# A change to a kernel

A Trainium2 kernel in raw Bass. Each change is traced through the code before it is run; then its result is given, and at the end why.

## The inputs

From the reference program:

~~~python
kernel_name = 'mk_recurrent_d1_jaxref_r8_177ea9'
~~~

The reference program's inputs, by name, type and shape:

~~~text
L0_attn_x: float32 [8, 256, 128]
L0_attn_W_u: float32 [128, 128]
L0_attn_b_u: float32 [128]
L0_attn_W_g: float32 [128, 128]
L0_attn_b_g: float32 [128]
L0_attn_A: float32 [128, 128]
L0_attn_Bm: float32 [128, 128]
L0_attn_Cm: float32 [128, 128]
L0_attn_D: float32 [128]
L0_ffn_Wqkv: float32 [6, 128, 3072]
L0_ffn_q_scale: float32 [6, 64]
L0_ffn_k_scale: float32 [6, 64]
L0_ffn_Wo: float32 [6, 1024, 128]
L0_ffn_ln_g: float32 [6, 128]
L0_ffn_ln_b: float32 [6, 128]
L0_ffn_W1: float32 [6, 128, 682]
L0_ffn_b1: float32 [6, 682]
L0_ffn_W2: float32 [6, 341, 128]
L0_ffn_b2: float32 [6, 128]
~~~

## The kernel

This version passes the check below.

~~~python
from contextlib import ExitStack
import numpy as np
import concourse.bass as bass
from concourse import mybir
F32 = mybir.dt.float32
BF16 = mybir.dt.bfloat16
I32 = mybir.dt.int32
ALU = mybir.AluOpType
ACT = mybir.ActivationFunctionType
AX_X = mybir.AxisListType.X
P = 128
B, N, D = 8, 256, 128
DEPTH, HEADS, DH, WINDOW = 6, 16, 64, 32
INNER = HEADS * DH
FF = int(D * 4 * 2 / 3)
FCH = [(c * P, min(P, FF - c * P)) for c in range(-(-FF // P))]
NCH = len(FCH)
QK_SCALE = 8.0
STEPS = DEPTH * B
SLOTS = 8
UNITS = STEPS * SLOTS
HP = HEADS // 2
QB = N // 64
KW = 96
PAD = WINDOW
NT = N // P
T = B * N
TILES = T // P
L_SCALE, L_TR = 4, 4
L_S = L_TR + 5
L_EXP, L_RS, L_NORM, L_PT, L_PV = L_S + 1, L_S + 2, L_S + 2, L_S + 3, L_S + 4
L_V = L_PV - SLOTS
F_WO = L_PV + SLOTS
F_MID, F_MEAN, F_CENT, F_VAR, F_STD, F_W1, F_GEL, F_W2, F_END = (F_WO + i for i in (1, 2, 2, 3, 4, 5, 6, 7, 8))
RSQRT_SEED = float(0x5F1FFFF9)
LEAD = 4
NEWTON = ((0.703952253, 0.703952253 * 2.38924456), (0.5, 1.5))
C_ID, C_MASK, C_TAB = 0, P, P + QB * KW
C_ALL = C_TAB + 4 * NT * DH
R_G, R_B, R_B1A, R_B1G, R_B2 = 0, 1, 2, 2 + NCH, 2 + 2 * NCH
R_ALL = 3 + 2 * NCH
def live(unit, count):
    return 0 <= unit < count if isinstance(unit, int) else True
def unit(s, par, v, lag):
    back = (v - lag) // SLOTS
    return s * SLOTS + v - lag, (v - lag) % SLOTS, s + back, (par + back) % 2
def batch(s, par, v, lag):
    back = (v - lag) // SLOTS
    here = (v - lag) % SLOTS == 0 and live(s + back, STEPS)
    return (s + back if here else None), (par + back) % 2
def wait(eng, sem, count):
    if not isinstance(count, int) or count > 0:
        eng.wait_ge(sem, count)
def all_steps(eng, step):
    for s in range(LEAD):
        step(s, s % 2)
    with eng.Fori(LEAD // 2, STEPS // 2) as j:
        step(2 * j, 0)
        step(2 * j + 1, 1)
    for s in range(STEPS, STEPS + LEAD):
        step(s, s % 2)
def gated_mix_kernel(nc, x, rec_w, rec_b, wqkv, wo, w1, w2, params, qk_scales, consts, out):
    with ExitStack() as ctx:
        def sb(name, shape, dt=F32):
            return ctx.enter_context(nc.sbuf_tensor(name, shape, dt))
        def sem(name):
            return ctx.enter_context(nc.semaphore(name))
        cst = sb("cst", [P, C_ALL])
        ident = cst[:, C_ID:C_ID + P]
        ident_bf = sb("ident_bf", [P, P], BF16)
        mask_bf = sb("mask_bf", [P, QB * KW], BF16)
        mean_w = sb("mean_w", [P, P])
        scales = sb("scales", [P, 4, DEPTH, DH])
        wqkv_sb = sb("wqkv_sb", [P, 3 * INNER])
        wo_sb = sb("wo_sb", [P, HP, D])
        w1_sb = sb("w1_sb", [P, 2 * FF])
        w2_sb = sb("w2_sb", [P, NCH, D])
        prm = sb("prm", [P, R_ALL])
        xT = sb("xT", [P, B, N])
        yT = sb("yT", [P, B, N])
        xw = sb("xw", [P, 2, PAD + N])
        table = sb("table", [P, 2, 2, NT, DH])
        sq = sb("sq", [P, 2, 512])
        t1 = sb("t1", [P, 8, 512])
        t2 = sb("t2", [P, 2, 512])
        ss = sb("ss", [P, 2, 4, 8])
        rn = sb("rn", [P, 2, 4, 8])
        nwt = sb("nwt", [P, 4, 8])
        QT = sb("QT", [P, 2, HP, QB, 2, 64])
        KT = sb("KT", [P, 2, HP, PAD + N])
        V = sb("V", [P, 2, QB, INNER])
        nmx = sb("nmx", [P, 2, QB])
        sm = sb("sm", [P, 4, QB])
        rs = sb("rs", [P, 4, QB])
        E = sb("E", [P, 4, QB, KW])
        PT = sb("PT", [KW, 2, QB, P])
        OT = sb("OT", [P, 2, HP, N])
        xm = sb("xm", [P, 2, N])
        xs = sb("xs", [P, N])
        xc = sb("xc", [P, N])
        xq = sb("xq", [P, N])
        std = sb("std", [P, N])
        rstd = sb("rstd", [P, N])
        xr = sb("xr", [P, N])
        xn = sb("xn", [P, N])
        gel = sb("gel", [P, NCH, N])
        hid = sb("hid", [P, NCH, N])
        x_tok = V[:, 0, 0:2, :].rearrange("p a b -> p (a b)").rearrange("p (t d) -> p t d", d=D)
        o_tok = V[:, 0, 2:4, :].rearrange("p a b -> p (a b)").rearrange("p (t d) -> p t d", d=D)
        U = V[:, 1, 0:2, :].rearrange("p a b -> p (a b)")
        G = V[:, 1, 2:4, :].rearrange("p a b -> p (a b)")
        Z = U.rearrange("p (b n) -> p b n", b=B)
        rw = sb("rw", [P, 6, P])
        rb = sb("rb", [P, 3])
        powA = sb("powA", [P, 2, 2, P])
        stats = sb("stats", [P, TILES, 6])
        mv = sb("mv", [P, TILES, 2])
        rst = sb("rst", [P, TILES])
        eps = sb("eps", [P, 1])
        def bank(name):
            return ctx.enter_context(nc.psum_tensor(name, [P, 512], F32))
        S_ps = [bank("S0"), bank("S1")]
        PT_ps = bank("PTb")
        O_ps = bank("Ob")
        F_ps = [bank("F0"), bank("F1")]
        QK_ps = bank("QKb")
        VT_ps = bank("VTb")
        banks = [S_ps[0], S_ps[1], PT_ps, O_ps, F_ps[0], F_ps[1], QK_ps, VT_ps]
        in_x, in_rec, in_cst, in_scl = sem("in_x"), sem("in_rec"), sem("in_cst"), sem("in_scl")
        in_wqk, in_wv, in_wo, in_ffn = sem("in_wqk"), sem("in_wv"), sem("in_wo"), sem("in_ffn")
        set_pool, set_dve = sem("set_pool"), sem("set_dve")
        st_done, mv_done, sd_done, ln_done, lnT_ready, xT_done = (
            sem("st_done"), sem("mv_done"), sem("sd_done"), sem("ln_done"), sem("lnT_ready"), sem("xT_done"))
        rec_mm, rec_act, u_done, uB_ready, Z_done, pow_ready, pow_done, yT_done = (
            sem("rec_mm"), sem("rec_act"), sem("u_done"), sem("uB_ready"), sem("Z_done"), sem("pow_ready"),
            sem("pow_done"), sem("yT_done"))
        scan_ready = sem("scan_ready")
        x_staged, tab_done = sem("x_staged"), sem("tab_done")
        qk_ready, sq_done, t12_done, ss_done = sem("qk_ready"), sem("sq_done"), sem("t12_done"), sem("ss_done")
        add_done, nw_seq, qk_norm = sem("add_done"), sem("nw_seq"), sem("qk_norm")
        tr_ready, tr_evac, v_ready, v_evac = sem("tr_ready"), sem("tr_evac"), sem("v_ready"), sem("v_evac")
        s_ready, max_done, exp_done = sem("s_ready"), sem("max_done"), sem("exp_done")
        rs_done, p_norm = sem("rs_done"), sem("p_norm")
        pt_ready, pt_evac, o_ready, o_evac = sem("pt_ready"), sem("pt_evac"), sem("o_ready"), sem("o_evac")
        ff_ready, mid_done, xs_done, cent_done, xq_done = (
            sem("ff_ready"), sem("mid_done"), sem("xs_done"), sem("cent_done"), sem("xq_done"))
        std_done, rstd_done, xr_done, xn_done, gel_done, hid_done, ff_final = (
            sem("std_done"), sem("rstd_done"), sem("xr_done"), sem("xn_done"), sem("gel_done"), sem("hid_done"),
            sem("ff_final"))
        g_done, prod_done, oT_ready, o_done, stored = (
            sem("g_done"), sem("prod_done"), sem("oT_ready"), sem("o_done"), sem("stored"))
        in_x2 = sem("in_x2")
        FF_USES = 4 + NCH
        K_WO, K_MEAN, K_VAR, K_W1, K_W2 = 0, 1, 2, 3, 3 + NCH
        NW_OPS = 2 + 3 * len(NEWTON)
        block = ctx.enter_context(nc.Block())
        @block.sync
        def _(sp):
            sp.dma_start(x_tok, x.rearrange("b (t p) d -> p (b t) d", p=P)).then_inc(in_x, 16)
            sp.dma_start(cst[:, :], consts).then_inc(in_cst, 16)
            sp.dma_start(rw[:, :, :], rec_w).then_inc(in_rec, 16)
            sp.dma_start(rb[:, :], rec_b).then_inc(in_rec, 16)
            sp.dma_start(wqkv_sb[:, 0:2 * INNER], wqkv[0, :, 0:2 * INNER]).then_inc(in_wqk, 16)
            sp.dma_start(wqkv_sb[:, 2 * INNER:], wqkv[0, :, 2 * INNER:]).then_inc(in_wv, 16)
            sp.dma_start(scales[:, :, :, :], qk_scales).then_inc(in_scl, 16)
            sp.dma_start(wo_sb[:, :, :], wo[0]).then_inc(in_wo, 16)
            sp.dma_start(w1_sb[:, :], w1[0]).then_inc(in_ffn, 16)
            sp.dma_start(w2_sb[:, :, :], w2[0]).then_inc(in_ffn, 16)
            sp.dma_start(prm[:, :], params[0]).then_inc(in_ffn, 16)
            with sp.Fori(1, DEPTH) as l:
                w_l = wqkv[bass.ds(l, 1)].rearrange("o p n -> (o p) n")
                sp.wait_ge(qk_ready, l * (B * SLOTS))
                sp.dma_start(wqkv_sb[:, 0:2 * INNER], w_l[:, 0:2 * INNER]).then_inc(in_wqk, 16)
                sp.wait_ge(v_ready, l * (B * SLOTS))
                sp.dma_start(wqkv_sb[:, 2 * INNER:], w_l[:, 2 * INNER:]).then_inc(in_wv, 16)
                sp.wait_ge(ff_ready, l * (B * FF_USES) - (FF_USES - 1))
                sp.dma_start(wo_sb[:, :, :], wo[bass.ds(l, 1)].rearrange("o p h n -> (o p) h n")).then_inc(in_wo, 16)
                sp.wait_ge(ff_final, l * B)
                sp.dma_start(w1_sb[:, :], w1[bass.ds(l, 1)].rearrange("o p n -> (o p) n")).then_inc(in_ffn, 16)
                sp.dma_start(w2_sb[:, :, :], w2[bass.ds(l, 1)].rearrange("o p c n -> (o p) c n")).then_inc(in_ffn, 16)
                sp.dma_start(prm[:, :], params[bass.ds(l, 1)].rearrange("o p n -> (o p) n")).then_inc(in_ffn, 16)
            sp.wait_ge(o_ready, UNITS)
            sp.dma_start(x_tok, x.rearrange("b (t p) d -> p (b t) d", p=P)).then_inc(in_x2, 16)
            for c in range(4):
                sp.wait_ge(o_done, c + 1)
                sp.dma_start(out[2 * c:2 * c + 2].rearrange("b (t p) d -> p (b t) d", p=P),
                             o_tok[:, 4 * c:4 * c + 4, :]).then_inc(stored, 16)
            sp.wait_ge(stored, 64)
        @block.tensor
        def _(pe):
            pe.wait_ge(in_cst, 16)
            pe.wait_ge(in_rec, 32)
            for t in range(TILES):
                pe.wait_ge(ln_done, t + 1)
                mm = pe.transpose(banks[t // 4][:, (t % 4) * P:(t % 4 + 1) * P], x_tok[:, t, :], ident)
                if t % 4 == 3:
                    mm.then_inc(lnT_ready, 1)
            xf = xT[:, :, :].rearrange("p b n -> p (b n)")
            Zf = U
            for c in range(4):
                pe.wait_ge(xT_done, c + 1)
                for k in range(2):
                    pe.matmul(banks[4 * k + c][:, :], rw[:, k, :], xf[:, 512 * c:512 * (c + 1)],
                              start=True, stop=True).then_inc(rec_mm, 1)
            for c in range(4):
                pe.wait_ge(u_done, c + 1)
                pe.matmul(banks[c][:, :], rw[:, 4, :], G[:, 512 * c:512 * (c + 1)],
                          start=True, stop=True).then_inc(uB_ready, 1)
            k, r = 1, 0
            while k < N:
                at, a_ = (rw[:, 3, :], rw[:, 2, :]) if r == 0 else (powA[:, r % 2, 0, :], powA[:, r % 2, 1, :])
                if r:
                    pe.wait_ge(pow_done, r)
                for c in range(4):
                    pe.wait_ge(Z_done, 4 * r + c + 1)
                    pe.matmul(banks[c][:, 0:2 * (N - k)].rearrange("p (b n) -> p b n", b=2), at,
                              Z[:, 2 * c:2 * c + 2, 0:N - k], start=True, stop=True).then_inc(scan_ready, 1)
                if 2 * k < N:
                    pe.matmul(banks[4 + r % 2][:, 0:P], a_, at, start=True, stop=True)
                    pe.matmul(banks[4 + r % 2][:, P:2 * P], at, a_, start=True, stop=True).then_inc(pow_ready, 1)
                k, r = 2 * k, r + 1
            for c in range(4):
                pe.wait_ge(Z_done, 4 * r + c + 1)
                pe.matmul(banks[4 + c][:, :], rw[:, 5, :], Zf[:, 512 * c:512 * (c + 1)],
                          start=True, stop=True).then_inc(scan_ready, 1)
            pe.wait_ge(yT_done, 4)
            pe.wait_ge(set_pool, 5)
            pe.wait_ge(set_dve, 4)
            def ff_use(s_par_of_f, use):
                return F_ps[(s_par_of_f + use) % 2]
            def step(s, par):
                for v in range(SLOTS):
                    g = s * SLOTS + v
                    if live(g, UNITS):
                        if v == 0:
                            if par == 0:
                                wait(pe, in_wqk, (s // B + 1) * 16)
                            wait(pe, x_staged, 2 * (s + 1))
                        wait(pe, t12_done, 2 * g)
                        half, tile, kind = v // 4, (v // 2) % 2, v % 2
                        pe.matmul(QK_ps[:, :], xw[:, par, PAD + P * tile:PAD + P * (tile + 1)],
                                  wqkv_sb[:, kind * INNER + 512 * half:kind * INNER + 512 * (half + 1)],
                                  start=True, stop=True).then_inc(qk_ready, 1)
                    a, hp, st, pr = unit(s, par, v, L_S)
                    if live(a, UNITS):
                        if hp % 4 == 0:
                            wait(pe, tr_evac, 2 * (st * SLOTS + 4 * (hp // 4 + 1)))
                        wait(pe, exp_done, QB * (a - 1))
                        for m in range(QB):
                            pe.matmul(S_ps[hp % 2][:, KW * m:KW * (m + 1)],
                                      QT[:, pr, hp, m, :, :].rearrange("p h q -> p (h q)"),
                                      KT[:, pr, hp, 64 * m:64 * m + KW],
                                      start=(m == 0), stop=False, skip_group_check=True)
                        pe.matmul(S_ps[hp % 2][:, 0:QB * KW], ident_bf[:, :], mask_bf[:, :], start=False, stop=True,
                                  skip_group_check=True).then_inc(s_ready, 1)
                    u, vv, st, pr = unit(s, par, v, L_V)
                    if live(u, UNITS):
                        if vv == 0 and pr == 0:
                            wait(pe, in_wv, (st // B + 1) * 16)
                        wait(pe, v_evac, u)
                        wait(pe, tr_evac, 2 * (g - L_TR))
                        m, half = vv // 2, vv % 2
                        pe.matmul(VT_ps[0:KW, :], xw[:, pr, 64 * m:64 * m + KW],
                                  wqkv_sb[:, 2 * INNER + 512 * half:2 * INNER + 512 * (half + 1)],
                                  start=True, stop=True).then_inc(v_ready, 1)
                    f, pr = batch(s, par, v, F_MEAN)
                    if f is not None:
                        wait(pe, xs_done, 2 * (f + 1))
                        pe.matmul(ff_use(pr, K_MEAN)[:, 0:N], mean_w[:, :], xs[:, :],
                                  start=True, stop=True).then_inc(ff_ready, 1)
                    f, pr = batch(s, par, v, F_VAR)
                    if f is not None:
                        wait(pe, xq_done, f + 1)
                        wait(pe, mid_done, f + 1)
                        pe.matmul(ff_use(pr, K_VAR)[:, 0:N], mean_w[:, :], xq[:, :],
                                  start=True, stop=True).then_inc(ff_ready, 1)
                    f, pr = batch(s, par, v, F_GEL)
                    if f is not None:
                        ff_w1(f, pr, [2])
                    a, hp, st, pr = unit(s, par, v, L_PT)
                    if live(a, UNITS):
                        wait(pe, p_norm, a + 1)
                        wait(pe, pt_evac, a)
                        for m in range(QB):
                            mm = pe.transpose(PT_ps[0:KW, P * m:P * (m + 1)], E[:, hp % 4, m, :], ident)
                        mm.then_inc(pt_ready, 1)
                    a, hp, st, pr = unit(s, par, v, L_PV)
                    if live(a, UNITS):
                        if hp == 0:
                            wait(pe, v_evac, (st + 1) * SLOTS)
                        wait(pe, pt_evac, a + 1)
                        wait(pe, o_evac, a)
                        for m in range(QB):
                            for h in range(2):
                                mm = pe.matmul(O_ps[64 * h:64 * h + 64, 64 * m:64 * m + 64],
                                               V[0:KW, pr, m, (2 * hp + h) * DH:(2 * hp + h + 1) * DH],
                                               PT[:, hp % 2, m, 64 * h:64 * h + 64], start=True, stop=True)
                        mm.then_inc(o_ready, 1)
                    u, vv, st, pr = unit(s, par, v, L_TR)
                    if live(u, UNITS):
                        wait(pe, qk_norm, u + 1)
                        if live(g - L_V, UNITS):
                            wait(pe, v_evac, g - L_V + 1)
                        wait(pe, tr_evac, 2 * u)
                        for i in range(4):
                            mm = pe.transpose(VT_ps[:, P * i:P * (i + 1)], t1[:, vv, P * i:P * (i + 1)], ident)
                        mm.then_inc(tr_ready, 1)
                    f, pr = batch(s, par, v, F_WO)
                    if f is not None:
                        if pr == 0:
                            wait(pe, in_wo, (f // B + 1) * 16)
                        wait(pe, o_evac, (f + 1) * SLOTS)
                        for h in range(HP):
                            mm = pe.matmul(ff_use(pr, K_WO)[:, 0:N], wo_sb[:, h, :], OT[:, pr, h, :],
                                           start=(h == 0), stop=(h == HP - 1))
                        mm.then_inc(ff_ready, 1)
                    f, pr = batch(s, par, v, F_W1)
                    if f is not None:
                        if pr == 0:
                            wait(pe, in_ffn, (f // B + 1) * 48)
                        wait(pe, xn_done, f + 1)
                        ff_w1(f, pr, [0, 1])
                    f, pr = batch(s, par, v, F_W2)
                    if f is not None:
                        wait(pe, hid_done, (f + 1) * NCH)
                        for r_ in range(NCH):
                            mm = pe.matmul(ff_use(pr, K_W2)[:, 0:N], w2_sb[:, r_, :], hid[:, r_, :],
                                           start=(r_ == 0), stop=(r_ == NCH - 1))
                        mm.then_inc(ff_ready, 1)
            def ff_w1(f, par, chunks):
                for r_ in chunks:
                    c0, w = FCH[r_]
                    fb = ff_use(par, K_W1 + r_)
                    if r_ == 0:
                        wait(pe, cent_done, f + 1)
                    if r_ == 1:
                        wait(pe, std_done, f + 1)
                    if r_ == 2:
                        wait(pe, hid_done, f * NCH + 1)
                    pe.matmul(fb[0:w, 0:N], w1_sb[:, c0:c0 + w], xn[:, :], start=True, stop=True)
                    pe.matmul(fb[0:w, N:2 * N], w1_sb[:, FF + c0:FF + c0 + w], xn[:, :],
                              start=True, stop=True).then_inc(ff_ready, 1)
            all_steps(pe, step)
            for c in range(4):
                pe.wait_ge(prod_done, c + 1)
                for i in range(4):
                    mm = pe.transpose(banks[c][:, P * i:P * (i + 1)], yT[:, 2 * c + i // 2, (i % 2) * P:(i % 2 + 1) * P],
                                      ident)
                mm.then_inc(oT_ready, 1)
        @block.scalar
        def _(act):
            act.wait_ge(set_dve, 4)
            act.wait_ge(mv_done, TILES)
            act.activation(rst[:, :], mv[:, :, 1], ACT.Sqrt, bias=eps[:, 0:1]).then_inc(sd_done, 1)
            xf = xT[:, :, :].rearrange("p b n -> p (b n)")
            for c in range(4):
                act.wait_ge(lnT_ready, c + 1)
                act.copy(xf[:, 512 * c:512 * (c + 1)], banks[c][:, :]).then_inc(xT_done, 1)
            act.wait_ge(in_rec, 32)
            for c in range(4):
                act.wait_ge(rec_mm, 2 * c + 1)
                act.activation(U[:, 512 * c:512 * (c + 1)], banks[c][:, :], ACT.Gelu,
                               bias=rb[:, 0:1]).then_inc(rec_act, 1)
            for c in range(4):
                act.wait_ge(rec_mm, 2 * c + 2)
                act.activation(G[:, 512 * c:512 * (c + 1)], banks[4 + c][:, :], ACT.Sigmoid,
                               bias=rb[:, 1:2]).then_inc(rec_act, 1)
            def stage(s, par):
                b = s % B
                src = xT[:, b, :] if isinstance(s, int) else xT[:, bass.ds(b, 1), :].rearrange("p o n -> p (o n)")
                act.copy(xw[0:64, par, PAD:PAD + N], src[0:64, :]).then_inc(x_staged, 1)
                act.copy(xw[64:P, par, PAD + 1:PAD + N], src[64:P, 0:N - 1]).then_inc(x_staged, 1)
            act.wait_ge(xT_done, 4)
            act.wait_ge(yT_done, 4)
            act.wait_ge(set_pool, 5)
            stage(0, 0)
            def step(s, par):
                for v in range(SLOTS):
                    g = s * SLOTS + v
                    f, pr = batch(s, par, v, F_STD)
                    if f is not None:
                        wait(act, ff_ready, f * FF_USES + K_VAR + 1)
                        act.activation(std[:, :], F_ps[(pr + K_VAR) % 2][:, 0:N], ACT.Sqrt,
                                       bias=eps[:, 0:1]).then_inc(std_done, 1)
                    f, pr = batch(s, par, v, F_GEL)
                    if f is not None:
                        gelus(f, pr, [0, 1])
                    f, pr = batch(s, par, v, F_VAR)
                    if f is not None:
                        wait(act, cent_done, f + 1)
                        act.activation(xq[:, :], xc[:, :], ACT.Square).then_inc(xq_done, 1)
                    if live(g, UNITS):
                        wait(act, qk_ready, g + 1)
                        wait(act, ss_done, g - 1)
                        act.activation(sq[:, v % 2, :], QK_ps[:, :], ACT.Square).then_inc(sq_done, 1)
                    f, pr = batch(s, par, v, F_GEL)
                    if f is not None:
                        gelus(f, pr, [2])
                    a, hp, st, pr = unit(s, par, v, L_EXP)
                    if live(a, UNITS):
                        wait(act, max_done, a + 1)
                        wait(act, pt_ready, a - 3)
                        for m in range(QB):
                            act.activation(E[:, hp % 4, m, :], S_ps[hp % 2][:, KW * m:KW * (m + 1)], ACT.Exp,
                                           bias=nmx[:, hp % 2, m:m + 1], accum_out=sm[:, hp % 4, m:m + 1])\
                               .then_inc(exp_done, 1)
                    a, hp, st, pr = unit(s, par, v, L_PT)
                    if live(a, UNITS):
                        wait(act, pt_ready, a + 1)
                        wait(act, o_ready, a - 1)
                        act.copy(PT[:, hp % 2, :, :], PT_ps[0:KW, :].rearrange("p (m q) -> p m q", m=QB))\
                           .then_inc(pt_evac, 1)
                    a, hp, st, pr = unit(s, par, v, L_PV)
                    if live(a, UNITS):
                        wait(act, o_ready, a + 1)
                        act.copy(OT[:, pr, hp, :], O_ps[:, 0:N]).then_inc(o_evac, 1)
                    u, vv, st, pr = unit(s, par, v, L_TR)
                    if live(u, UNITS):
                        half, tile, kind = vv // 4, (vv // 2) % 2, vv % 2
                        wait(act, tr_ready, u + 1)
                        if vv % 4 == 0:
                            wait(act, s_ready, (st - 2) * SLOTS + 4 * (half + 1))
                        if kind == 0:
                            for h in range(2):
                                act.copy(QT[64 * h:64 * h + 64, pr, 4 * half:4 * half + 4, 2 * tile:2 * tile + 2, h, :],
                                         VT_ps[64 * h:64 * h + 64, :].rearrange("p (i m q) -> p i m q", i=4, m=2))\
                                   .then_inc(tr_evac, 1)
                        else:
                            act.copy(KT[:, pr, 4 * half:4 * half + 4, PAD + P * tile:PAD + P * (tile + 1)],
                                     VT_ps[:, :].rearrange("p (i q) -> p i q", i=4)).then_inc(tr_evac, 2)
                    f, pr = batch(s, par, v, F_MID)
                    if f is not None:
                        wait(act, mid_done, f + 1)
                        act.copy(xs[0:64, :], xm[0:64, pr, :]).then_inc(xs_done, 1)
                        act.copy(xs[64:P, 1:N], xm[64:P, pr, 0:N - 1]).then_inc(xs_done, 1)
                    if v == 6 and live(s + 1, STEPS):
                        wait(act, qk_ready, s * SLOTS)
                        wait(act, v_ready, s * SLOTS)
                        stage(s + 1, 1 - par)
            def gelus(f, par, chunks):
                for r_ in chunks:
                    w = FCH[r_][1]
                    wait(act, ff_ready, f * FF_USES + K_W1 + r_ + 1)
                    act.activation(gel[0:w, r_, :], F_ps[(par + K_W1 + r_) % 2][0:w, N:2 * N], ACT.Gelu,
                                   bias=prm[0:w, R_B1G + r_:R_B1G + r_ + 1]).then_inc(gel_done, 1)
            all_steps(act, step)
            for c in range(4):
                act.wait_ge(ff_final, STEPS - 6 + 2 * c)
                act.activation(xT[:, 2 * c:2 * c + 2, :], xT[:, 2 * c:2 * c + 2, :], ACT.Silu).then_inc(g_done, 1)
        @block.vector
        def _(dve):
            dve.memset(eps[:, :], 1e-5).then_inc(set_dve, 1)
            dve.memset(mean_w[:, :], 1.0 / D).then_inc(set_dve, 1)
            dve.wait_ge(in_cst, 16)
            dve.tensor_copy(ident_bf[:, :], ident).then_inc(set_dve, 1)
            dve.tensor_copy(mask_bf[:, :], cst[:, C_MASK:C_MASK + QB * KW]).then_inc(set_dve, 1)
            dve.wait_ge(in_x, 16)
            for t in range(TILES):
                dve.bn_stats(stats[:, t, :], x_tok[:, t, :]).then_inc(st_done, 1)
            for t in range(TILES):
                dve.wait_ge(st_done, t + 1)
                dve.bn_aggr(mv[:, t, :], stats[:, t, :]).then_inc(mv_done, 1)
            dve.wait_ge(sd_done, 1)
            dve.reciprocal(rst[:, :], rst[:, :]).then_inc(sd_done, 1)
            dve.wait_ge(sd_done, 2)
            dve.wait_ge(mv_done, TILES)
            for t in range(TILES):
                dve.tensor_scalar(x_tok[:, t, :], x_tok[:, t, :], mv[:, t, 0:1], rst[:, t:t + 1],
                                  ALU.subtract, ALU.mult).then_inc(ln_done, 1)
            for c in range(4):
                dve.wait_ge(rec_act, 4 + c + 1)
                dve.tensor_tensor(G[:, 512 * c:512 * (c + 1)], U[:, 512 * c:512 * (c + 1)],
                                  G[:, 512 * c:512 * (c + 1)], ALU.mult).then_inc(u_done, 1)
            for c in range(4):
                dve.wait_ge(uB_ready, c + 1)
                dve.wait_ge(u_done, 4)
                dve.tensor_copy(U[:, 512 * c:512 * (c + 1)], banks[c][:, :]).then_inc(Z_done, 1)
            k, r = 1, 0
            while k < N:
                if 2 * k < N:
                    pass
                for c in range(4):
                    dve.wait_ge(scan_ready, 4 * r + c + 1)
                    dve.wait_ge(Z_done, 4 * r + c + 1)
                    zc = Z[:, 2 * c:2 * c + 2, k:N]
                    dve.tensor_tensor(zc, zc, banks[c][:, 0:2 * (N - k)].rearrange("p (b n) -> p b n", b=2),
                                      ALU.add).then_inc(Z_done, 1)
                if 2 * k < N:
                    dve.wait_ge(pow_ready, r + 1)
                    dve.tensor_copy(powA[:, (r + 1) % 2, :, :].rearrange("p a n -> p (a n)"),
                                    banks[4 + r % 2][:, 0:2 * P]).then_inc(pow_done, 1)
                k, r = 2 * k, r + 1
            yf = yT[:, :, :].rearrange("p b n -> p (b n)")
            for c in range(4):
                dve.wait_ge(scan_ready, 4 * r + c + 1)
                dve.tensor_scalar(yf[:, 512 * c:512 * (c + 1)], banks[4 + c][:, :], rb[:, 2:3], None,
                                  ALU.add).then_inc(yT_done, 1)
            dve.wait_ge(in_scl, 16)
            def step(s, par):
                if par == 0 and live(s, STEPS):
                    l = s // B
                    for kind in range(2):
                        for cs in range(2):
                            base = cst[:, C_TAB + (2 * kind + cs) * NT * DH:C_TAB + (2 * kind + cs + 1) * NT * DH]\
                                .rearrange("p (t d) -> p t d", t=NT)
                            scl = scales[:, 2 * kind + cs, bass.ds(l, 1), :] if not isinstance(s, int) else \
                                scales[:, 2 * kind + cs, l:l + 1, :]
                            dve.tensor_tensor(table[:, kind, cs, :, :], base, scl.to_broadcast([P, NT, DH]),
                                              ALU.mult).then_inc(tab_done, 1)
                for v in range(SLOTS):
                    g = s * SLOTS + v
                    f, pr = batch(s, par, v, F_GEL)
                    if f is not None:
                        hidden(f, pr, [0, 1])
                    f, pr = batch(s, par, v, F_END)
                    if f is not None:
                        finish(f, pr)
                    f, pr = batch(s, par, v, F_MID)
                    if f is not None:
                        b = f % B
                        xb = xT[:, b, :] if isinstance(f, int) else \
                            xT[:, bass.ds(b, 1), :].rearrange("p o n -> p (o n)")
                        wait(dve, ff_ready, f * FF_USES + K_WO + 1)
                        dve.tensor_tensor(xm[:, pr, :], F_ps[(pr + K_WO) % 2][:, 0:N], xb, ALU.add)\
                           .then_inc(mid_done, 1)
                    a, hp, st, pr = unit(s, par, v, L_RS)
                    if live(a, UNITS):
                        wait(dve, exp_done, (a + 1) * QB)
                        wait(dve, p_norm, a - 3)
                        dve.reciprocal(rs[:, hp % 4, :], sm[:, hp % 4, :]).then_inc(rs_done, 1)
                    if live(g, UNITS):
                        half, tile, kind = v // 4, (v // 2) % 2, v % 2
                        if v == 0 and par == 0:
                            wait(dve, tab_done, 4 * (s // 2 + 1))
                        q8 = QK_ps[:, :].rearrange("p (h c d) -> p h c d", h=8, c=2)
                        tab = table[:, kind, :, tile, :].rearrange("p a (c d) -> p a c d", c=2)
                        wait(dve, sq_done, g + 1)
                        wait(dve, tr_ready, g - 7)
                        dve.tensor_tensor(t1[:, v, :].rearrange("p (h d) -> p h d", h=8),
                                          QK_ps[:, :].rearrange("p (h d) -> p h d", h=8),
                                          table[:, kind, 0, tile, :].unsqueeze(1).to_broadcast([P, 8, DH]),
                                          ALU.mult).then_inc(t12_done, 1)
                        wait(dve, add_done, g - 1)
                        dve.tensor_tensor(t2[:, v % 2, :].rearrange("p (h c d) -> p h c d", h=8, c=2),
                                          q8[:, :, ::-1, :],
                                          tab[:, 1].unsqueeze(1).to_broadcast([P, 8, 2, DH // 2]),
                                          ALU.mult).then_inc(t12_done, 1)
                        dve.tensor_reduce(ss[:, half, v % 4, :],
                                          sq[:, v % 2, :].rearrange("p (h d) -> p h d", h=8), AX_X, ALU.add)\
                           .then_inc(ss_done, 1)
                    a, hp, st, pr = unit(s, par, v, L_S)
                    if live(a, UNITS):
                        wait(dve, s_ready, a + 1)
                        wait(dve, exp_done, QB * (a - 1))
                        Sv = S_ps[hp % 2][:, 0:QB * KW].rearrange("p (m k) -> p m k", m=QB)
                        dve.tensor_reduce(nmx[:, hp % 2, :], Sv, AX_X, ALU.max, negate=True).then_inc(max_done, 1)
                    u, vv, st, pr = unit(s, par, v, L_V)
                    if live(u, UNITS):
                        wait(dve, v_ready, u + 1)
                        if vv == 0:
                            wait(dve, o_ready, (st - 1) * SLOTS)
                        dve.tensor_copy(V[0:KW, pr, vv // 2, 512 * (vv % 2):512 * (vv % 2 + 1)],
                                        VT_ps[0:KW, :]).then_inc(v_evac, 1)
                    if v % 4 == 3 and live(g, UNITS):
                        half = v // 4
                        seq = (s * 2 + half) * NW_OPS
                        x_, y_ = ss[:, half, :, :], rn[:, half, :, :]
                        wait(dve, ss_done, g + 1)
                        dve.tensor_scalar(x_, x_, 1e-24, None, ALU.max).then_inc(nw_seq, 1)
                        wait(dve, nw_seq, seq + 1)
                        wait(dve, qk_norm, g - 7)
                        dve.tensor_scalar(y_.bitcast(I32), x_.bitcast(I32), -0.5, RSQRT_SEED,
                                          ALU.mult, ALU.add).then_inc(nw_seq, 1)
                        for n, (factor, const) in enumerate(NEWTON):
                            wait(dve, nw_seq, seq + 3 * n + 2)
                            dve.scalar_tensor_tensor(out=nwt[:, :, :], in0=y_, scalar=factor, in1=y_, op0=ALU.mult,
                                                     op1=ALU.mult).then_inc(nw_seq, 1)
                            wait(dve, nw_seq, seq + 3 * n + 3)
                            dve.tensor_tensor(nwt[:, :, :], nwt[:, :, :], x_, ALU.mult).then_inc(nw_seq, 1)
                            wait(dve, nw_seq, seq + 3 * n + 4)
                            dve.scalar_tensor_tensor(out=y_, in0=nwt[:, :, :], scalar=const, in1=y_, op0=ALU.subtract,
                                                     op1=ALU.mult).then_inc(nw_seq, 1)
                    f, pr = batch(s, par, v, F_CENT)
                    if f is not None:
                        wait(dve, ff_ready, f * FF_USES + K_MEAN + 1)
                        wait(dve, xs_done, 2 * (f + 1))
                        dve.tensor_tensor(xc[:, :], xs[:, :], F_ps[(pr + K_MEAN) % 2][:, 0:N], ALU.subtract)\
                           .then_inc(cent_done, 1)
                    f, pr = batch(s, par, v, F_STD)
                    if f is not None:
                        wait(dve, std_done, f + 1)
                        dve.reciprocal(rstd[:, :], std[:, :]).then_inc(rstd_done, 1)
                        wait(dve, rstd_done, f + 1)
                        dve.tensor_tensor(xr[:, :], xc[:, :], rstd[:, :], ALU.mult).then_inc(xr_done, 1)
                        if pr == 0:
                            wait(dve, in_ffn, (f // B + 1) * 48)
                        wait(dve, xr_done, f + 1)
                        dve.tensor_scalar(xn[:, :], xr[:, :], prm[:, R_G:R_G + 1], prm[:, R_B:R_B + 1],
                                          ALU.mult, ALU.add).then_inc(xn_done, 1)
                    f, pr = batch(s, par, v, F_GEL)
                    if f is not None:
                        hidden(f, pr, [2])
            def hidden(f, par, chunks):
                for r_ in chunks:
                    w = FCH[r_][1]
                    wait(dve, gel_done, f * NCH + r_ + 1)
                    dve.scalar_tensor_tensor(out=hid[0:w, r_, :], in0=F_ps[(par + K_W1 + r_) % 2][0:w, 0:N],
                                             scalar=prm[0:w, R_B1A + r_:R_B1A + r_ + 1], in1=gel[0:w, r_, :],
                                             op0=ALU.add, op1=ALU.mult).then_inc(hid_done, 1)
            def finish(f, par):
                b = f % B
                xb = xT[:, b, :] if isinstance(f, int) else xT[:, bass.ds(b, 1), :].rearrange("p o n -> p (o n)")
                wait(dve, ff_ready, (f + 1) * FF_USES)
                wait(dve, mid_done, f + 1)
                dve.scalar_tensor_tensor(out=xb, in0=F_ps[(par + K_W2) % 2][:, 0:N], scalar=prm[:, R_B2:R_B2 + 1],
                                         in1=xm[:, par, :], op0=ALU.add, op1=ALU.add).then_inc(ff_final, 1)
            all_steps(dve, step)
            for c in range(4):
                dve.wait_ge(g_done, c + 1)
                yc = yT[:, 2 * c:2 * c + 2, :]
                dve.tensor_tensor(yc, yc, xT[:, 2 * c:2 * c + 2, :], ALU.mult).then_inc(prod_done, 1)
            dve.wait_ge(in_x2, 16)
            for c in range(4):
                dve.wait_ge(oT_ready, c + 1)
                dve.tensor_tensor(o_tok[:, 4 * c:4 * c + 4, :], banks[c][:, :].rearrange("p (t d) -> p t d", t=4),
                                  x_tok[:, 4 * c:4 * c + 4, :], ALU.add).then_inc(o_done, 1)
        @block.gpsimd
        def _(pool):
            pool.memset(QT[:, :, :, :, :, :].rearrange("p a b c d e -> p (a b c d e)"), 0.0).then_inc(set_pool, 1)
            pool.memset(KT[:, :, :, 0:PAD], 0.0).then_inc(set_pool, 1)
            pool.memset(xw[:, :, 0:PAD + 1], 0.0).then_inc(set_pool, 1)
            pool.memset(hid[:, NCH - 1, :], 0.0).then_inc(set_pool, 1)
            pool.memset(xs[:, 0:1], 0.0).then_inc(set_pool, 1)
            pool.wait_ge(set_pool, 5)
            def step(s, par):
                for v in range(SLOTS):
                    g = s * SLOTS + v
                    if live(g, UNITS):
                        wait(pool, t12_done, 2 * (g + 1))
                        pool.tensor_tensor(t1[:, v, :], t1[:, v, :], t2[:, v % 2, :], ALU.add).then_inc(add_done, 1)
                    u, vv, st, pr = unit(s, par, v, L_SCALE)
                    if live(u, UNITS):
                        if vv % 4 == 0:
                            wait(pool, nw_seq, (st * 2 + vv // 4 + 1) * NW_OPS)
                        wait(pool, add_done, u + 1)
                        w = t1[:, vv, :].rearrange("p (h d) -> p h d", h=8)
                        pool.tensor_tensor(w, w, rn[:, vv // 4, vv % 4, :].unsqueeze(2).to_broadcast([P, 8, DH]),
                                           ALU.mult).then_inc(qk_norm, 1)
                    a, hp, st, pr = unit(s, par, v, L_NORM)
                    if live(a, UNITS):
                        wait(pool, rs_done, a + 1)
                        pool.tensor_tensor(E[:, hp % 4, :, :], E[:, hp % 4, :, :],
                                           rs[:, hp % 4, :].unsqueeze(2).to_broadcast([P, QB, KW]),
                                           ALU.mult).then_inc(p_norm, 1)
            all_steps(pool, step)
def shape_constants():
    c = np.zeros((P, C_ALL), np.float32)
    c[:, C_ID:C_ID + P] = np.eye(P, dtype=np.float32)
    q = np.arange(P)[:, None] % 64
    k = np.arange(KW)[None, :]
    allowed = (k >= q) & (k <= q + WINDOW)
    for m in range(QB):
        ok = allowed & (k >= WINDOW) if m == 0 else allowed
        c[:, C_MASK + KW * m:C_MASK + KW * (m + 1)] = np.where(ok, 0.0, -1e30)
    half = np.arange(0, DH, 2, dtype=np.float32)
    inv_freq = (1.0 / np.float32(10000.0) ** (half / DH)).astype(np.float32)
    t = np.arange(N, dtype=np.float32)
    freqs = t[:, None] * inv_freq[None, :]
    freqs = np.concatenate([freqs, freqs], -1)
    base = (half + np.float32(0.4 * DH)) / np.float32(1.4 * DH)
    power = (t - N // 2) / (WINDOW // 2)
    scale = (base[None, :] ** power[:, None]).astype(np.float32)
    scale = np.concatenate([scale, scale], -1)
    sign = np.where(np.arange(DH) < DH // 2, -1.0, 1.0).astype(np.float32)
    cos, sin = np.cos(freqs), np.sin(freqs) * sign
    for i, tab in enumerate((QK_SCALE * cos * scale, QK_SCALE * sin * scale, cos / scale, sin / scale)):
        c[:, C_TAB + i * NT * DH:C_TAB + (i + 1) * NT * DH] = \
            tab.reshape(NT, P, DH).transpose(1, 0, 2).reshape(P, NT * DH).astype(np.float32)
    return c
def kernel(**inputs):
    import concourse.bacc as bacc
    from concourse.bass_utils import run_bass_kernel_spmd
    i = {k: np.asarray(v) for k, v in inputs.items()}
    def cols(a, n):
        a = np.concatenate([a, np.zeros((DEPTH, n * P - a.shape[1]), a.dtype)], 1)
        return a.reshape(DEPTH, n, P).transpose(0, 2, 1)
    qs, ks = i["L0_ffn_q_scale"], i["L0_ffn_k_scale"]
    swap = np.concatenate([np.arange(DH // 2, DH), np.arange(DH // 2)])
    w2 = i["L0_ffn_W2"]
    w2 = np.concatenate([w2, np.zeros((DEPTH, NCH * P - FF, D), w2.dtype)], 1)
    b1 = i["L0_ffn_b1"]
    arrays = {
        "x": i["L0_attn_x"],
        "rec_w": np.stack([i["L0_attn_W_u"].T, i["L0_attn_W_g"].T, i["L0_attn_A"], i["L0_attn_A"].T,
                           i["L0_attn_Bm"].T, i["L0_attn_Cm"].T], 1),
        "rec_b": np.stack([i["L0_attn_b_u"], i["L0_attn_b_g"], i["L0_attn_D"]], 1),
        "wqkv": i["L0_ffn_Wqkv"],
        "wo": i["L0_ffn_Wo"].reshape(DEPTH, HP, P, D).transpose(0, 2, 1, 3),
        "w1": i["L0_ffn_W1"],
        "w2": w2.reshape(DEPTH, NCH, P, D).transpose(0, 2, 1, 3),
        "params": np.concatenate([cols(i["L0_ffn_ln_g"], 1), cols(i["L0_ffn_ln_b"], 1), cols(b1[:, :FF], NCH),
                                  cols(b1[:, FF:], NCH), cols(i["L0_ffn_b2"], 1)], 2),
        "qk_scales": np.broadcast_to(np.stack([qs, qs[:, swap], ks, ks[:, swap]])[None], (P, 4, DEPTH, DH)),
        "consts": shape_constants(),
    }
    arrays = {k: np.ascontiguousarray(v) for k, v in arrays.items()}
    nc = bacc.Bacc("TRN2", target_bir_lowering=False, num_devices=1)
    aps = {k: nc.dram_tensor(f"in_{k}", v.shape, mybir.dt.from_np(v.dtype), kind="ExternalInput").ap()
           for k, v in arrays.items()}
    out = nc.dram_tensor("out", i["L0_attn_x"].shape, F32, kind="ExternalOutput").ap()
    gated_mix_kernel(nc, aps["x"], aps["rec_w"], aps["rec_b"], aps["wqkv"], aps["wo"], aps["w1"], aps["w2"],
                     aps["params"], aps["qk_scales"], aps["consts"], out)
    r = run_bass_kernel_spmd(nc, [{f"in_{k}": v for k, v in arrays.items()}], core_ids=[0])
    return r.results[0]["out"]
~~~

## The check

Each version is built for the chip and then run in the instruction-level simulator with its race detector on. The run must end, and the outputs must be finite and agree with the reference within bounds. A version can fail by a data race, a semaphore race, a deadlock, NaN or inf, wrong values, a read of memory that it has not written, or a refusal by the build. The simulator fills memory that was never written with NaN and refuses most reads of bytes that still belong to an earlier tile. The race detector takes semaphore waits and drains, with what follows from them, as order. Queue order serves between TensorE's matmuls and transposes, except in the row-tile case below; on another engine it does not order a compute instruction's write after an earlier compute instruction's read, whatever the distance. It also counts as data races, when nothing orders them, two engines on one PSUM bank and 32-partition quadrant, reads included; two matmuls from different row tiles of one tiling mode into one bank and quadrant; and two Pool instructions in which different Q7 cores both read or both write the same 16 partitions, the cores being counted from each operand's start partition. A wait on an engine's compute instruction covers its earlier compute instructions. Most reads of SBUF or PSUM bytes last written under another tensor's name are refused, padding included.

## Change 1, to the kernel above

~~~diff
--- before.py
+++ after.py
@@ -48,6 +48,8 @@
     back = (v - lag) // SLOTS
     here = (v - lag) % SLOTS == 0 and live(s + back, STEPS)
     return (s + back if here else None), (par + back) % 2
+def upto(count, most):
+    return min(count, most) if isinstance(count, int) else count
 def wait(eng, sem, count):
     if not isinstance(count, int) or count > 0:
         eng.wait_ge(sem, count)
@@ -241,6 +243,14 @@
                         pe.matmul(QK_ps[:, :], xw[:, par, PAD + P * tile:PAD + P * (tile + 1)],
                                   wqkv_sb[:, kind * INNER + 512 * half:kind * INNER + 512 * (half + 1)],
                                   start=True, stop=True).then_inc(qk_ready, 1)
+                    u, vv, st, pr = unit(s, par, v, L_TR)
+                    if live(u, UNITS):
+                        wait(pe, qk_norm, u + 1)
+                        wait(pe, v_evac, upto(g - L_V, UNITS))
+                        wait(pe, tr_evac, 2 * u)
+                        for i in range(4):
+                            mm = pe.transpose(VT_ps[:, P * i:P * (i + 1)], t1[:, vv, P * i:P * (i + 1)], ident)
+                        mm.then_inc(tr_ready, 1)
                     a, hp, st, pr = unit(s, par, v, L_S)
                     if live(a, UNITS):
                         if hp % 4 == 0:
@@ -253,16 +263,6 @@
                                       start=(m == 0), stop=False, skip_group_check=True)
                         pe.matmul(S_ps[hp % 2][:, 0:QB * KW], ident_bf[:, :], mask_bf[:, :], start=False, stop=True,
                                   skip_group_check=True).then_inc(s_ready, 1)
-                    u, vv, st, pr = unit(s, par, v, L_V)
-                    if live(u, UNITS):
-                        if vv == 0 and pr == 0:
-                            wait(pe, in_wv, (st // B + 1) * 16)
-                        wait(pe, v_evac, u)
-                        wait(pe, tr_evac, 2 * (g - L_TR))
-                        m, half = vv // 2, vv % 2
-                        pe.matmul(VT_ps[0:KW, :], xw[:, pr, 64 * m:64 * m + KW],
-                                  wqkv_sb[:, 2 * INNER + 512 * half:2 * INNER + 512 * (half + 1)],
-                                  start=True, stop=True).then_inc(v_ready, 1)
                     f, pr = batch(s, par, v, F_MEAN)
                     if f is not None:
                         wait(pe, xs_done, 2 * (f + 1))
@@ -296,15 +296,17 @@
                                                V[0:KW, pr, m, (2 * hp + h) * DH:(2 * hp + h + 1) * DH],
                                                PT[:, hp % 2, m, 64 * h:64 * h + 64], start=True, stop=True)
                         mm.then_inc(o_ready, 1)
-                    u, vv, st, pr = unit(s, par, v, L_TR)
+                    u, vv, st, pr = unit(s, par, v, L_V)
                     if live(u, UNITS):
-                        wait(pe, qk_norm, u + 1)
-                        if live(g - L_V, UNITS):
-                            wait(pe, v_evac, g - L_V + 1)
-                        wait(pe, tr_evac, 2 * u)
-                        for i in range(4):
-                            mm = pe.transpose(VT_ps[:, P * i:P * (i + 1)], t1[:, vv, P * i:P * (i + 1)], ident)
-                        mm.then_inc(tr_ready, 1)
+                        if vv == 0 and pr == 0:
+                            wait(pe, in_wv, (st // B + 1) * 16)
+                        if not live(g - L_TR, UNITS):
+                            wait(pe, v_evac, u)
+                        wait(pe, tr_evac, 2 * upto(g - L_TR + 1, UNITS))
+                        m, half = vv // 2, vv % 2
+                        pe.matmul(VT_ps[0:KW, :], xw[:, pr, 64 * m:64 * m + KW],
+                                  wqkv_sb[:, 2 * INNER + 512 * half:2 * INNER + 512 * (half + 1)],
+                                  start=True, stop=True).then_inc(v_ready, 1)
                     f, pr = batch(s, par, v, F_WO)
                     if f is not None:
                         if pr == 0:
@@ -393,27 +395,6 @@
                         wait(act, qk_ready, g + 1)
                         wait(act, ss_done, g - 1)
                         act.activation(sq[:, v % 2, :], QK_ps[:, :], ACT.Square).then_inc(sq_done, 1)
-                    f, pr = batch(s, par, v, F_GEL)
-                    if f is not None:
-                        gelus(f, pr, [2])
-                    a, hp, st, pr = unit(s, par, v, L_EXP)
-                    if live(a, UNITS):
-                        wait(act, max_done, a + 1)
-                        wait(act, pt_ready, a - 3)
-                        for m in range(QB):
-                            act.activation(E[:, hp % 4, m, :], S_ps[hp % 2][:, KW * m:KW * (m + 1)], ACT.Exp,
-                                           bias=nmx[:, hp % 2, m:m + 1], accum_out=sm[:, hp % 4, m:m + 1])\
-                               .then_inc(exp_done, 1)
-                    a, hp, st, pr = unit(s, par, v, L_PT)
-                    if live(a, UNITS):
-                        wait(act, pt_ready, a + 1)
-                        wait(act, o_ready, a - 1)
-                        act.copy(PT[:, hp % 2, :, :], PT_ps[0:KW, :].rearrange("p (m q) -> p m q", m=QB))\
-                           .then_inc(pt_evac, 1)
-                    a, hp, st, pr = unit(s, par, v, L_PV)
-                    if live(a, UNITS):
-                        wait(act, o_ready, a + 1)
-                        act.copy(OT[:, pr, hp, :], O_ps[:, 0:N]).then_inc(o_evac, 1)
                     u, vv, st, pr = unit(s, par, v, L_TR)
                     if live(u, UNITS):
                         half, tile, kind = vv // 4, (vv // 2) % 2, vv % 2
@@ -428,6 +409,27 @@
                         else:
                             act.copy(KT[:, pr, 4 * half:4 * half + 4, PAD + P * tile:PAD + P * (tile + 1)],
                                      VT_ps[:, :].rearrange("p (i q) -> p i q", i=4)).then_inc(tr_evac, 2)
+                    f, pr = batch(s, par, v, F_GEL)
+                    if f is not None:
+                        gelus(f, pr, [2])
+                    a, hp, st, pr = unit(s, par, v, L_EXP)
+                    if live(a, UNITS):
+                        wait(act, max_done, a + 1)
+                        wait(act, pt_ready, a - 3)
+                        for m in range(QB):
+                            act.activation(E[:, hp % 4, m, :], S_ps[hp % 2][:, KW * m:KW * (m + 1)], ACT.Exp,
+                                           bias=nmx[:, hp % 2, m:m + 1], accum_out=sm[:, hp % 4, m:m + 1])\
+                               .then_inc(exp_done, 1)
+                    a, hp, st, pr = unit(s, par, v, L_PT)
+                    if live(a, UNITS):
+                        wait(act, pt_ready, a + 1)
+                        wait(act, o_ready, a - 1)
+                        act.copy(PT[:, hp % 2, :, :], PT_ps[0:KW, :].rearrange("p (m q) -> p m q", m=QB))\
+                           .then_inc(pt_evac, 1)
+                    a, hp, st, pr = unit(s, par, v, L_PV)
+                    if live(a, UNITS):
+                        wait(act, o_ready, a + 1)
+                        act.copy(OT[:, pr, hp, :], O_ps[:, 0:N]).then_inc(o_evac, 1)
                     f, pr = batch(s, par, v, F_MID)
                     if f is not None:
                         wait(act, mid_done, f + 1)
@@ -509,6 +511,13 @@
                                               ALU.mult).then_inc(tab_done, 1)
                 for v in range(SLOTS):
                     g = s * SLOTS + v
+                    u, vv, st, pr = unit(s, par, v, L_V + 1)
+                    if live(u, UNITS):
+                        wait(dve, v_ready, u + 1)
+                        if vv == 0:
+                            wait(dve, o_ready, (st - 1) * SLOTS)
+                        dve.tensor_copy(V[0:KW, pr, vv // 2, 512 * (vv % 2):512 * (vv % 2 + 1)],
+                                        VT_ps[0:KW, :]).then_inc(v_evac, 1)
                     f, pr = batch(s, par, v, F_GEL)
                     if f is not None:
                         hidden(f, pr, [0, 1])
@@ -554,13 +563,6 @@
                         wait(dve, exp_done, QB * (a - 1))
                         Sv = S_ps[hp % 2][:, 0:QB * KW].rearrange("p (m k) -> p m k", m=QB)
                         dve.tensor_reduce(nmx[:, hp % 2, :], Sv, AX_X, ALU.max, negate=True).then_inc(max_done, 1)
-                    u, vv, st, pr = unit(s, par, v, L_V)
-                    if live(u, UNITS):
-                        wait(dve, v_ready, u + 1)
-                        if vv == 0:
-                            wait(dve, o_ready, (st - 1) * SLOTS)
-                        dve.tensor_copy(V[0:KW, pr, vv // 2, 512 * (vv % 2):512 * (vv % 2 + 1)],
-                                        VT_ps[0:KW, :]).then_inc(v_evac, 1)
                     if v % 4 == 3 and live(g, UNITS):
                         half = v // 4
                         seq = (s * 2 + half) * NW_OPS
@@ -635,9 +637,6 @@
             def step(s, par):
                 for v in range(SLOTS):
                     g = s * SLOTS + v
-                    if live(g, UNITS):
-                        wait(pool, t12_done, 2 * (g + 1))
-                        pool.tensor_tensor(t1[:, v, :], t1[:, v, :], t2[:, v % 2, :], ALU.add).then_inc(add_done, 1)
                     u, vv, st, pr = unit(s, par, v, L_SCALE)
                     if live(u, UNITS):
                         if vv % 4 == 0:
@@ -652,6 +651,9 @@
                         pool.tensor_tensor(E[:, hp % 4, :, :], E[:, hp % 4, :, :],
                                            rs[:, hp % 4, :].unsqueeze(2).to_broadcast([P, QB, KW]),
                                            ALU.mult).then_inc(p_norm, 1)
+                    if live(g, UNITS):
+                        wait(pool, t12_done, 2 * (g + 1))
+                        pool.tensor_tensor(t1[:, v, :], t1[:, v, :], t2[:, v % 2, :], ALU.add).then_inc(add_done, 1)
             all_steps(pool, step)
 def shape_constants():
     c = np.zeros((P, C_ALL), np.float32)
~~~

### Trace

1. Hunks in order:
   - `upto` is a new build-time clamp.
   - PE: the TR block (VT_ps, t1, tr_ready) moves up behind QK, with `v_evac` now `upto(g - L_V, UNITS)`.
   - PE: the V block leaves its place ahead of TR and comes back after PV, waiting `tr_evac` at `2 * upto(g - L_TR + 1, UNITS)`, and `v_evac` only where TR is not live.
   - ACT: the TR evacuation (QT, KT, tr_evac) moves ahead of GEL[2], EXP, PT and PV.
   - DVE: the V evacuation (V, v_evac) moves to the slot top with lag 6.
   - Pool: ADD (t1, t2, add_done) moves behind SCALE and NORM.

2. Constants: L_TR=4, L_V=5, L_S=9, L_EXP=10, L_RS=L_NORM=11, L_PT=12, L_PV=13, UNITS=384. In slot g, PE now issues QK(g), TR(g-4), S(g-9), PT(g-12), PV(g-13), V(g-5).

3. Is bank VT_ps ever touched by two engines at once? `banks[7]` carries both TR and V.
   - g=4: TR(0) has counts -1 and 0, so both waits are skipped. V(-1) is not live.
   - g=5: TR(1) waits tr_evac 2. V(0) waits tr_evac 4, both transposes copied out.
   - g=6: TR(2) waits v_evac 1, so V(0) has been read.
   - g=100: TR(96) waits v_evac 95, units 0..94 read, and tr_evac 192. V(95) waits tr_evac 194, which includes TR(96). V(95) follows TR(96) on PE, whose v_evac 95 covers V(94).
   - ACT's read of TR lies between tr_ready and tr_evac, and DVE's read between v_ready and v_evac. The alternation is closed.

4. Tail. g=387: TR(383) waits v_evac 382; V(382) waits tr_evac 768. g=388: TR is dead, so V(383) waits v_evac 383 and tr_evac 2*min(385,384)=768. Each unit adds 2 to tr_evac (two +1 copies or one +2), a total of 768, so the count is reachable. Loop trips are s=4..47, g at most 383, so an unclamped expression never passes its total. `live` returns True there, and TR really is live.

5. DVE lag 6. `unit(s, par, v, L_V + 1)` gives s*8+v-6 with parity from (v-6)//8; g=6 gives unit 0, parity 0. The last evacuation, 383, falls in slot 389, below 416. Can it overwrite V under a PV read? Unit st*8 waits `o_ready, (st - 1) * SLOTS`, so batch st-2 is fully read. PV of that batch's last unit is in slot st*8+4; the evacuation is in st*8+6. PV reads after `v_evac, (st + 1) * SLOTS`; unit st*8+7 is copied at DVE's top of slot st*8+13, the same slot as that PV. That needs only V in PE slot st*8+12.

6. Does a cycle arise? TR(g-4) needs DVE's slot-g top, which needs v_ready from PE slot g-1. It also needs qk_norm from Pool's first block of slot g, fed by add_done of slot g-4 and Newton of DVE slot g-1. ACT TR(g-4) follows SQ(g), and QK(g) precedes TR on PE. PE V(g-5) needs that ACT copy. Nothing ahead of it on ACT needs PE work after V in slot g: STD, GEL[0,1] and the square use PE or DVE results of earlier slots. PE's GEL chunk 2 waits hid_done from hidden[0,1], fed by gelus[0,1], placed before ACT TR. DVE max(g-9) needs S(g-9), which needs only TR and earlier counts; at hp%4==0, TR through unit g-6. EXP(g-10) needs max from slot g-1. No cycle.

7. Does ADD moved behind SCALE break t1 or t2? SCALE(g-4) waits add_done g-3, issued in slot g-4. DVE t2(g) waits add_done g-1, meaning ADD(g-2) in Pool slot g-2; ahead of it NORM(g-13) needs RS(g-13) of DVE slot g-2, placed before t1. t1(g) is rewritten after tr_ready g-7, so TR(g-8), which itself waited for qk_norm. Closed.

8. ACT overwriting QT and KT: `s_ready, (st - 2) * SLOTS + 4 * (half + 1)` moved with the copy. xw restaging waits `v_ready, s * SLOTS`; V(s*8-1) is in slot s*8+4, staging in s*8+6. wqkv reload waits v_ready 64l, and V(64l) waits in_wv in slot 64l+5.

9. Do write-after-read orders leaning on the moved waits survive? OT(f+2) is written after o_ready of slot f*8+29, past WO(f) in slot f*8+21. nwt is rewritten after nw_seq seq+1, covering the prior pass. sq, nmx, sm, E, rs keep their own waits. F_ps uses keep cent_done, std_done and hid_done. The final x_tok DMA waits o_ready 384, past every v_evac.

10. Forecast: no fault found. The riskiest new access is V(g-5) writing VT_ps right after TR(g-4); it is closed by `wait(pe, tr_evac, 2 * upto(g - L_TR + 1, UNITS))`, and the return side by `wait(pe, v_evac, upto(g - L_V, UNITS))`.

Verdict before the run: it passes the check (chance of passing: 93 in 100).

### Result

The version passed the check.

## Why change 1 passed

A near version failed with a data race:

~~~text
PsumBankConflict: PSUM bank conflict (core 0): PE WRITE(VTb) and the earlier DVE READ(VTb) both use PSUM bank 7, partitions 0-31, and nothing orders them: the earlier instruction is DVE instruction #3672 and engine PE is only synchronized with DVE instructions through #3669.
Prior Instruction I-4847 : DVE TensorCopy wait:S[v_ready]>=383 out=[dt.float32@V_set+7168:[[8192, 96], [1, 512]]] in=[dt.float32@VTb_set:[[512, 96], [1, 512]]]  update:S[v_evac]++1
[cut]
~~~

From that version to this one:

~~~diff
--- before.py
+++ after.py
@@ -301,4 +301,6 @@
                         if vv == 0 and pr == 0:
                             wait(pe, in_wv, (st // B + 1) * 16)
+                        if not live(g - L_TR, UNITS):
+                            wait(pe, v_evac, u)
                         wait(pe, tr_evac, 2 * upto(g - L_TR + 1, UNITS))
                         m, half = vv // 2, vv % 2
~~~

The tightest place is bank `VT_ps`, shared by the transposes TR and the projection V. While TR runs, the V matmul needs no `v_evac` wait of its own. TR(g-4) precedes V(g-5) on PE and waits `upto(g - L_V, UNITS)`, so units through g-6 have been read. V(g-5) then waits `tr_evac`, `2 * upto(g - L_TR + 1, UNITS)`, for the copies of TR(g-4).

TR ends at g=387. There TR(383) waits `v_evac` 382, which covers units through 381, and V(382) follows. At g=388 only V(383) is left. Its `tr_evac` count is 768, the same as V(382) already waited for, so it adds no order. The line `if not live(g - L_TR, UNITS):` with `wait(pe, v_evac, u)` supplies `v_evac` 383, the read of V(382).

The near version lacks exactly these two lines. Its message names a PE write of VTb against the DVE copy that waits `v_ready` >= 383, which is unit 382's evacuation. The PE instruction's id is not printed, but the write is V(383): it is the only PE write of `VT_ps` after V(382), and the added lines emit a wait for that unit alone. The rule that two engines on one bank and 32-partition quadrant must be ordered is in the stated check and the message. The Trainium skill's PSUM page describes the same collision as a hardware error. Neither version has a chip run: not run.

The trace in hindsight. The forecast was right. Steps 3 and 4 decided it: step 3 for the steady alternation, step 4 for the tail, where "V(383) waits v_evac 383" is the very wait that the near version lacks. Recount: g-L_TR = 384 is not live, u = 383, and `tr_evac` is 2*384 = 768. Step 10 names the two steady-state lines and omits the tail guard, although step 4 had checked it. In step 9, "sq, nmx, sm, E, rs keep their own waits" was asserted without counts. The pass settles that the checker found no race and no deadlock there; it settles nothing about the chip.

To carry over. When a reordered software pipeline lets one block inherit a buffer-release wait from another block on the same engine, check the drain slots where the other block is no longer live, and count what the remaining waits cover there.
